# A change to a kernel

A Trainium2 kernel in raw Bass. Each change is traced through the code before it is run; then its result is given, and at the end why.

## The inputs

From the reference program:

~~~python
kernel_name = 'mk_lm_tower_d1_tok_ids256_r4_e03eda'
~~~

The reference program's inputs, by name, type and shape:

~~~text
x: int32 [4, 512]
mask_BSS_b0_1: bool [4, 512, 512]
fside_BSS_rel_dist: float32 [4, 512, 512]
L0_tok_atom_embed: float32 [100, 64]
L0_tok_neighbor_embed: float32 [100, 64]
L0_tok_w_rd: float32 [64]
L0_tok_w1: float32 [128, 64]
L0_tok_b1: float32 [64]
L0_tok_gamma: float32 [64]
L0_tok_beta: float32 [64]
L0_tok_w2: float32 [64, 64]
L0_tok_b2: float32 [64]
L0_attn_pos_phases: float32 [4096, 32]
L0_attn_window_deltas: float32 [5]
L0_attn_mc_w: float32 [64, 64]
L0_attn_mc_b: float32 [64]
L0_attn_hop_w1: float32 [96, 64]
L0_attn_hop_b1: float32 [64]
L0_attn_hop_w2: float32 [64, 132]
L0_attn_hop_b2: float32 [132]
L0_attn_cpe_w: float32 [64, 32]
L0_attn_cpe_b: float32 [32]
L0_attn_ve_w: float32 [64, 64]
L0_attn_ve_b: float32 [64]
L0_attn_kce_w: float32 [64, 64]
L0_attn_kce_b: float32 [64]
L0_attn_ksk_w1: float32 [128, 64]
L0_attn_ksk_b1: float32 [64]
L0_attn_ksk_w2: float32 [64, 32]
L0_attn_ksk_b2: float32 [32]
L0_attn_sg_w1: float32 [64, 32]
L0_attn_sg_b1: float32 [32]
L0_attn_sg_w2: float32 [32, 1]
L0_attn_sg_b2: float32 [1]
L0_attn_ln_g: float32 [64]
L0_attn_ln_b: float32 [64]
L0_attn_out_w: float32 [64, 64]
L0_attn_out_b: float32 [64]
L0_ffn_Wg: float32 [64, 8]
L0_ffn_bg: float32 [8]
L0_ffn_W1: float32 [8, 64, 128]
L0_ffn_b1: float32 [8, 128]
L0_ffn_W2: float32 [8, 128, 64]
L0_ffn_b2: float32 [8, 64]
~~~

## The kernel

This version passes the check below. Parts that the changes do not touch are left out, as marked.

~~~python
from contextlib import ExitStack
import numpy as np
import concourse.bass as bass
from concourse import mybir
F32 = mybir.dt.float32
F32R = mybir.dt.float32r
U8 = mybir.dt.uint8
I8 = mybir.dt.int8
I32 = mybir.dt.int32
ALU = mybir.AluOpType
ACT = mybir.ActivationFunctionType
AX_X = mybir.AxisListType.X
P = 128
B, L, D = 4, 512, 64
NG, NH_ = 2, 2
NC = L // P
ATOMS = 100
PH, H, W = 32, 4, 5
E, HID = 8, 128
SGH = 32
EPS = 1e-5
BIG = 2.0 ** 100
PI = float(np.float32(np.pi))
TWO_PI = 6.283185
C1 = 6.28125
C2 = float(2 * np.pi - 6.28125)
ROUND = 1.5 * 2.0 ** 23
MASK_ROWS = 32
VK = 2 * (2 * D + PH)
EARLY = [("atom_T1", D + 1, ATOMS), ("neigh_T", D, ATOMS), ("w1a_b1", D + 1, D), ("w1b", D, D),
         ("w_rd", D, 1), ("part_id", P, 1), ("gamma", P, 1), ("beta", P, 1), ("w2_bd", P, P),
         ("b2_rows", P, D), ("ident", P, P), ("tri", P, P)]
FOLD = [("pp_tok", P, NC * PH), ("deltas", P, W), ("kce_T_bd", P, P), ("ksk1c_bd", P, P), ("ksk1c_dup", D, P),
        ("kce_b", D, 1), ("ksk_b1", P, 1), ("vk_bd", P, VK), ("vk_b", P, VK), ("ln_g", P, 1), ("out_bd", P, P),
        ("ln_b", D, P), ("out_w", D, D), ("out_b", P, D)]
LATE = [("pp_T", PH, L), ("hop1x_bd", P, P), ("hop1p", PH, P), ("hop_b1", P, 1), ("ksk1x_bd", P, P),
        ("sg1_bd", P, 2 * SGH), ("sg_b1", 2 * SGH, 1), ("sg2_bd", 2 * SGH, 2), ("sg_b2", P, 1),
        ("ksk2_bd", P, 2 * PH), ("ksk_b2", P, PH), ("hop2c_bd", P, 2 * P), ("hop_b2c", P, P),
        ("hop2w_bd", P, 2 * H), ("hop_b2w", P, H)]
FFN = [("wg", P, E), ("bg", P, E), ("e_w1", P, E * HID), ("e_w2", P, E * D), ("e_b2", P, D),
       ("tie", P, E), ("sel_hi", P, 1), ("sel_lo", P, 1)]
ORDER = ("T0 T0 T0 T1 T0 T1 T0 T1 T0 T0 T1 W0 T1 P0 T1 P0 T1 P0 Q0 P0 P0 Q0 P1 Q0 Q0 P1 Q0 Q0 Q0 Q0 P1 C0 "
         "P1 P1 C0 Q1 C0 Q1 C0 C0 Q1 C0 Q1 Q1 Q1 Q1 Q1 C0 C0 C0 C1 C1 C1 C1 C1 X0 C1 X0 C1 C1 C1 X0 X1 X0 "
         "X0 X1 X0 X0 X0 X0 X0 X0 X0 X0 X0 X0 X1 X0 X0 X1 X0 X0 X0 X0 X1 X1 X1 X0 X0 X0 X1 X1 X1 X1 X1 X1 "
         "X1 X1 X1 X1 X1 X1 X1 X1 X1 X1 X1").split()
def follow(stages):
    running = {}
    for name in ORDER:
        if name not in running:
            running[name] = stages[name[0]](int(name[1]))
        next(running[name])
def offsets(table):
    at, out = 0, {}
    for name, rows, cols in table:
        out[name] = (rows, at, at + cols)
        at += cols
    return out, at
def tower(nc, ids, dist, mask, early, folded, late, ffn, mrows, out):
    early_at, early_n = offsets(EARLY)
# ... lines 60 to 62 left out
    with ExitStack() as ctx:
        def sb(name, shape, dt=F32):
            return ctx.enter_context(nc.sbuf_tensor(name, shape, dt))
        def sem(name):
            return ctx.enter_context(nc.semaphore(name))
        bank = [ctx.enter_context(nc.psum_tensor(f"bank{i}", [P, 512], F32)) for i in range(8)]
# ... lines 69 to 72 left out
        def view(tile, table):
            return {k: tile[0:r, a:b] for k, (r, a, b) in table.items()}
        K = view(early_sb, early_at) | view(late_sb, late_at) | view(ffn_sb, ffn_at) | view(fold_sb, fold_at)
        ones = sb("ones", [P, 512])
# ... lines 77 to 85 left out
        row_bias = sb("row_bias", [P, D])
        NA = NC * PH + W
        ang = sb("ang", [P, NA])
        ang_n = sb("ang_n", [P, NA])
        ang_abs = sb("ang_abs", [P, NA])
        ang_sin = sb("ang_sin", [P, NA])
        ang_cos = sb("ang_cos", [P, NA])
        half_turn = sb("half_turn", [P, NC, PH])
        vk_mean = sb("vk_mean", [P, 4])
        d_exp = sb("d_exp", [P, W])
        w1hi = sb("w1hi", [P, E * HID], F32R)
        w1lo = sb("w1lo", [D + MASK_ROWS, E * HID], F32R)
        w2hl = sb("w2hl", [P, E, 2 * D], F32R)
        eb2 = sb("eb2", [D + MASK_ROWS, 2 * D], F32R)
        onehot = sb("onehot", [ATOMS, B * L])
        neigh = sb("neigh", [P, B, NC, D])
        dist_sb = sb("dist_sb", [P, B, NC, L])
        mask_in = sb("mask_in", [P, B, NC, L // 4], I32)
        mask_sb = mask_in[:, :, :, :].bitcast(U8)
        sq = sb("sq", [P, 8, D + 1])
        sq_c = sb("sq_c", [P, 8, D + 1])
        h = sb("h", [P, NG, NC, NH_, D])
        hc = sb("hc", [P, NC, NH_, D])
        x = sb("x", [P, NG, NC, NH_, D])
        st_sum = sb("st_sum", [P, 8])
# ... lines 111 to 117 left out
        rs_y = sb("rs_y", [P, 40])
        proj = sb("proj", [P, 5, L])
        x_t, cx, hop_g, ksk_g, sg_g = [proj[0:n, i] for i, n in enumerate((P, P, P, P, 2 * SGH))]
        vk = sb("vk", [P, NG, NC, VK])
        vk_flat = vk[:, 1].rearrange("p c k -> p (c k)")
# ... lines 123 to 152 left out
        h3 = sb("h3", [P, NG, NC, NH_, D])
        xhl = sb("xhl", [P, 8, 2 * D + D // 2], F32R)
        x2 = hc
        xp1 = [sb(f"xp1_{g}", [P, 8 * P], F32R) for g in range(NG)]
        xp2 = [sb(f"xp2_{g}", [D + MASK_ROWS, 8 * P], F32R) for g in range(NG)]
        score = sb("score", [P, 8, E])
        sel = sb("sel", [P, 8, E])
        sel2 = sb("sel2", [P, 8, E])
        best = sb("best", [P, 8])
        mask_flat = mask_in[:, :, :, :].rearrange("p b c l -> p (b c l)").bitcast(F32)
        mrow_in = mask_flat[0:D + MASK_ROWS, 0:1024]
        mrow_lo = mask_flat[0:D + MASK_ROWS, 1024:2048]
        hid = proj[:, 0:3]
        y_t = proj[:, 3:5]
        hid_hi = sb("hid_hi", [P, 3, 512], F32R)
        hid_lo = sb("hid_lo", [P, 3, 512], F32R)
        early_in, ids_in, fold_in, late_in, ffn_in = [sem(n + "_in") for n in ("early", "ids", "fold", "late", "ffn")]
        dist_in = [sem(f"dist_in{b}") for b in range(B)]
        stored = sem("stored")
        dve_step, pool_step = sem("dve_step"), sem("pool_step")
        names = """ones_set w1_centred tables_mm tables_set onehot_set neigh_mm neigh_set zeros_set diag_off
            dist_masked h1_mm h1_copied h1t_mm h1_sq h1_norm hn_mm f_set h2_mm h_set x_centred x_sq x_set
            trig_abs trig_set kang_set fold_mm fold_set fused_set
            xt_mm xt_set cx_set hop_mm hop_set sg_mm sg_set vk_mm vk_set z_mm zg_set tg_set ksk_mm ksk_set
            center_mm center_set center_tanh st_mm st_set kq_tanh st_tanh gate_set gate_mm gate_read
            w_pre w_exp at_arg at_set kph_abs_set k_feat th_set tha_set sin_set cos_set q_sum phi_set mag_set th_shifted q_cos q_sin
            ktr_mm ktr_set qtr_mm qtr_set s_mm s_masked state_mm state_set out_mm comb_copied comb_sq values_set th_base gcr_set stored_q
            cct_mm cct_set attn_mm h3_set hx_set
            x2_centred x2_sq xhl_set xp1_mm xp1_set score_mm score_read mask_set xp2_mm xp2_set w1_hi w1_lo
            hid_mm hid_set hi_set lo_dve lo_pool w2_hi w2_lo y_mm y_copied yt_mm y_set""".split()
        S = {n: sem(n) for n in names}
        hid_bank = (0, 1, 3)
        def low_part(at):
            on_dve = [n for n in range(at + 1) if n % 3 != 2]
            return ("lo_dve", len(on_dve)) if at in on_dve else ("lo_pool", at + 1 - len(on_dve))
        x_bank = (0, 4)
        block = ctx.enter_context(nc.Block())
        def v8(t):
            return t.rearrange("p c f d -> p (c f) d")
        def bc(t, n):
            return t.unsqueeze(2).broadcast_to([P, t.shape[1], n])
        def rows_bc(t, n):
            return t.unsqueeze(1).broadcast_to([P, n, t.shape[1]])
        def b3(i):
            return bank[i][:, :].rearrange("p (t d) -> p t d", d=D)
        def pair(t, c):
            return t[:, c, :, :].rearrange("p f d -> p (f d)")
        def flat(t):
            return t.rearrange("p a b -> p (a b)")
        def values(g):
            return vk[:, g, :, 2 * D:4 * D].rearrange("p c (f d) -> p c f d", d=D)
        @block.sync
        def _(sp):
            sp.dma_start(early_sb[:, :], early).then_inc(early_in, 16)
            sp.dma_start(ids_sb, ids.broadcast_to([ATOMS, B * L])).then_inc(ids_in, 16)
            def load(b):
                sp.dma_start(mask_in[:, b], mask[b].rearrange("(c p) j -> p c j", p=P)).then_inc(dist_in[b], 16)
                sp.dma_start(dist_sb[:, b], dist[b].rearrange("(c p) j -> p c j", p=P)).then_inc(dist_in[b], 16)
            load(0)
            load(1)
            sp.dma_start(fold_sb[:, :], folded).then_inc(fold_in, 16)
            load(2)
            load(3)
            sp.dma_start(late_sb[:, :], late).then_inc(late_in, 16)
            sp.dma_start(ffn_sb[:, :], ffn).then_inc(ffn_in, 16)
            sp.wait_ge(S["dist_masked"], 2 * B)
            sp.dma_start(mrow_in[D:D + MASK_ROWS, :], mrows).then_inc(ffn_in, 16)
            for g in range(NG):
                for k in range(2):
                    sp.wait_ge(S["y_set"], 2 * g + k + 1)
                    for f in range(NH_):
                        sp.dma_start(out[2 * g + f, 2 * k * P:(2 * k + 2) * P].rearrange("(c p) d -> p c d", p=P),
                                     h[:, g, 2 * k:2 * k + 2, f]).then_inc(stored, 16)
            sp.wait_ge(stored, 2 * 16 * B)
        @block.gpsimd
        def _(pool):
            nc.gpsimd.memset(zeros[:, :], 0.0).then_inc(S["zeros_set"], 1)
            nc.gpsimd.memset(ones[:, :], 1.0).then_inc(S["ones_set"], 1)
            nc.gpsimd.memset(half_pi[:, :], PI / 2).then_inc(S["ones_set"], 1)
            nc.gpsimd.memset(sq[:, :, D:D + 1], EPS).then_inc(S["ones_set"], 1)
            nc.gpsimd.memset(sq_c[:, :, D:D + 1], EPS).then_inc(S["ones_set"], 1)
            nc.gpsimd.iota(invpos[:, :], [[1, L]], base=1, channel_multiplier=0,
                           allow_small_or_imprecise_dtypes=True).then_inc(S["ones_set"], 1)
            nc.gpsimd.memset(xhl[:, :, 2 * D + 16:2 * D + 18].bitcast(F32), 1.0).then_inc(S["ones_set"], 1)
            nc.gpsimd.memset(xhl[:, :, 2 * D + 18:].bitcast(F32), 0.0).then_inc(S["ones_set"], 1)
            def token(g):
                for f in range(NH_):
                    b = 2 * g + f
                    pool.wait_ge(dist_in[b], 32)
                    for c in range(NC):
                        diag = mask_sb[:, b, c, c * P:(c + 1) * P].bitcast(I8)
                        nc.gpsimd.affine_select(out=diag, in_=diag, compare_op=ALU.not_equal, fill=0.0, base=0,
                                                pattern=[[-1, P]], channel_multiplier=1).then_inc(S["diag_off"], 1)
                    yield
# ... lines 247 to 250 left out
                if g == 0:
                    pool.wait_ge(S["trig_set"], 2)
                    for n in range(NG):
                        for f in range(NH_):
                            for k, trig in ((0, ang_cos), (1, ang_sin)):
                                dst = feat[:, n, 1, :, k * PH:(k + 1) * PH].rearrange("p (c f) q -> p c f q", f=2)[:, :, f]
                                nc.gpsimd.tensor_copy(dst, trig[:, 0:NC * PH].rearrange("p (c q) -> p c q", q=PH)
                                                      ).then_inc(S["kang_set"], 1)
                yield
            def project(g):
                yield
                pool.wait_ge(S["fused_set"], 1)
                pool.wait_ge(S["x_set"], g + 1)
                pool.wait_ge(S["xt_mm"], g + 1)
                nc.gpsimd.tensor_tensor(v8(x[:, g]), v8(h[:, g]), v8(x[:, g]), ALU.add).then_inc(pool_step, 1)
                pool.wait_ge(pool_step, g + 1)
                nc.gpsimd.tensor_tensor(v8(x[:, g]), v8(x[:, g]), rows_bc(row_bias[:, :], 8),
                                        ALU.add).then_inc(S["hx_set"], 1)
                yield
                yield
                pool.wait_ge(S["vk_set"], NC * (g + 1))
                pool.wait_ge(S["gate_set"], g + 1)
                gate2 = gate[:, g].rearrange("p (c f) -> p c f", f=2).unsqueeze(3).broadcast_to([P, NC, NH_, D])
                nc.gpsimd.tensor_tensor(values(g), values(g), gate2, ALU.mult).then_inc(S["values_set"], 1)
                yield
                yield
            def queries(g):
                yield
                pool.wait_ge(S["center_tanh"], 2 * g + 2)
                if g:
                    pool.wait_ge(S["sin_set"], 2 * g)
                    pool.wait_ge(S["tha_set"], 2 * g)
                nc.gpsimd.tensor_tensor(th[:].rearrange("p (c f) (h q) -> p c (f h) q", f=2, q=PH),
                                        t_c[:, g].rearrange("p (c f) (h q) -> p c (f h) q", f=2, q=PH),
                                        half_turn[:].unsqueeze(2).broadcast_to([P, NC, 2 * H, PH]),
# ... lines 286 to 288 left out
                yield
                pool.wait_ge(S["k_feat"], 2 * g + 1)
                pool.wait_ge(S["gcr_set"], g + 1)
                stored_q = feat[:, g, 0, :, D:P]
                nc.gpsimd.tensor_tensor(stored_q, stored_q, bc(gcr[:, g], D), ALU.mult).then_inc(S["stored_q"], 1)
                pool.wait_ge(S["phi_set"], g + 1)
                t3 = th[:, 4:8].rearrange("p t (h q) -> p (t h) q", q=PH)
                pool.wait_ge(S["th_base"], g + 1)
                nc.gpsimd.tensor_tensor(t3, t3, bc(phi[:, 16:32], PH), ALU.add).then_inc(S["th_shifted"], 1)
                yield
                yield
                for k in range(2):
                    pool.wait_ge(S["cos_set"], 2 * g + k + 1)
                    q3 = q_sc[:, 0, 4 * k:4 * k + 4].rearrange("p t (h q) -> p (t h) q", q=PH)
                    pool.wait_ge(S["mag_set"], g + 1)
                    nc.gpsimd.tensor_tensor(q3, q3, bc(mag[:, 16 * k:16 * k + 16], PH), ALU.mult).then_inc(S["q_cos"], 1)
                    yield
            def chunks(g):
                for _ in range(9):
                    yield
            def weights(g):
                pool.wait_ge(ffn_in, 32)
                pool.wait_ge(S["w1_hi"], 2)
                nc.gpsimd.tensor_tensor(w1lo[0:D, :], K["e_w1"][0:D, :], w1hi[:].bitcast(F32)[0:D, :],
                                        ALU.subtract).then_inc(S["w1_lo"], 1)
                pool.wait_ge(S["w2_hi"], 2)
                nc.gpsimd.tensor_tensor(w2hl[:, :, D:2 * D], K["e_w2"].rearrange("p (e d) -> p e d", d=D),
                                        w2hl[:, :, 0:D].bitcast(F32), ALU.subtract).then_inc(S["w2_lo"], 1)
                mr = slice(D, D + MASK_ROWS)
                pool.wait_ge(S["w2_lo"], 1)
                nc.gpsimd.tensor_tensor(eb2[mr, D:2 * D], K["e_b2"][mr, :], eb2[mr, 0:D].bitcast(F32),
                                        ALU.subtract).then_inc(S["w2_lo"], 1)
                pool.wait_ge(S["w2_lo"], 2)
                yield
            def experts(g):
                yield
                yield
                yield
                yield
                for n in range(-1, 18):
                    if 0 <= n < 16 and low_part(16 * g + n)[0] == "lo_pool":
                        at = 16 * g + n
                        pool.wait_ge(S["hi_set"], at + 1)
                        if at >= 3:
                            pool.wait_ge(S["y_mm"], at - 2)
                        nc.gpsimd.tensor_tensor(hid_lo[:, at % 3], hid[:, at % 3], hid_hi[:, at % 3].bitcast(F32),
                                                ALU.subtract).then_inc(S["lo_pool"], 1)
                    yield
                yield
            follow({"T": token, "P": project, "Q": queries, "C": chunks, "W": weights, "X": experts})
        @block.scalar
        def _(act):
            def token(g):
                act.wait_ge(S["neigh_mm"], g + 1)
                nc.scalar.copy(neigh[:, 2 * g:2 * g + 2].rearrange("p b c d -> p (b c) d"),
                               b3(5 if g == 0 else 7)).then_inc(S["neigh_set"], 1)
                yield
                yield
                act.wait_ge(S["h1_mm"], 2 * g + 2)
                if g:
                    act.wait_ge(S["h1t_mm"], g)
                nc.scalar.copy(h1_t[:, :], bank[4][:, :]).then_inc(S["h1_copied"], 1)
                yield
                act.wait_ge(S["h1t_mm"], g + 1)
# ... lines 353 to 372 left out
            def project(g):
                act.wait_ge(late_in, 16)
                act.wait_ge(S["xt_mm"], g + 1)
                if g:
                    act.wait_ge(S["vk_mm"], NC * g)
                    act.wait_ge(S["ksk_mm"], g)
                nc.scalar.copy(x_t[:, :], bank[0][:, :]).then_inc(S["xt_set"], 1)
                yield
                act.wait_ge(S["hop_mm"], g + 1)
                if g:
                    act.wait_ge(S["center_mm"], 2 * g)
                nc.scalar.activation(hop_g[:, :], bank[1][:, :], ACT.Gelu, bias=K["hop_b1"]).then_inc(S["hop_set"], 1)
                act.wait_ge(S["sg_mm"], g + 1)
                nc.scalar.activation(sg_g[:, :], bank[2][0:2 * SGH, :], ACT.Gelu,
                                     bias=K["sg_b1"]).then_inc(S["sg_set"], 1)
                yield
                act.wait_ge(S["ksk_mm"], g + 1)
                act.wait_ge(S["fold_set"], 1)
                if g:
                    act.wait_ge(S["st_mm"], g)
                nc.scalar.activation(ksk_g[:, :], bank[2][:, :], ACT.Gelu,
                                     bias=ksk_bias[:, :]).then_inc(S["ksk_set"], 1)
                act.wait_ge(S["zg_set"], g + 1)
# ... lines 396 to 408 left out
            def queries(g):
# ... lines 410 to 414 left out
                for k in range(2):
                    for n, src, bias, scale in ((3, kph[:, g, k], None, TWO_PI / 2), (2, kph_abs[:, k], half_pi, -TWO_PI / 2)):
                        ins = nc.scalar.activation(feat[:, g, k, :, n * PH:(n + 1) * PH], src, ACT.Sin, scale=scale,
                                                   **({"bias": bias[:, :]} if bias is not None else {}))
                    ins.then_inc(S["k_feat"], 1)
                yield
# ... lines 421 to 435 left out
            def chunks(g):
                for k in range(2):
                    act.wait_ge(S["ktr_mm"], 2 * g + k + 1)
                    if g:
                        act.wait_ge(S["out_mm"], NC * g)
                    nc.scalar.copy(k_t[:, 2 * k:2 * k + 2].rearrange("p c f i -> p (c f i)"),
                                   bank[4 + k][:, :]).then_inc(S["ktr_set"], 1)
                yield
                for k in range(2):
                    act.wait_ge(S["qtr_mm"], 2 * g + k + 1)
                    nc.scalar.copy(q_t[:, 2 * k:2 * k + 2].rearrange("p c f i -> p (c f i)"),
                                   bank[6 + k][:, :]).then_inc(S["qtr_set"], 1)
                yield
# ... lines 449 to 452 left out
                act.wait_ge(S["out_mm"], NC * (g + 1))
                if g:
                    act.wait_ge(S["h3_set"], g)
                nc.scalar.activation(sq_c[:, :, 0:D], b3(7), ACT.Square, scale=D ** -0.5).then_inc(S["comb_sq"], 1)
                nc.scalar.copy(comb[:].rearrange("p c f d -> p (c f d)"), bank[7][:, :]).then_inc(S["comb_copied"], 1)
                yield
                act.wait_ge(S["cct_mm"], g + 1)
                nc.scalar.copy(cc_t[:, :], bank[4][:, :]).then_inc(S["cct_set"], 1)
                yield
                yield
            def weights(g):
                act.wait_ge(ffn_in, 32)
                nc.scalar.copy(w1hi[:, :], K["e_w1"]).then_inc(S["w1_hi"], 1)
                nc.scalar.copy(w1lo[D:D + MASK_ROWS, :], mrow_in[D:D + MASK_ROWS, :]).then_inc(S["w1_hi"], 1)
                nc.scalar.copy(w2hl[:, :, 0:D], K["e_w2"].rearrange("p (e d) -> p e d", d=D)).then_inc(S["w2_hi"], 1)
                nc.scalar.copy(eb2[D:D + MASK_ROWS, 0:D], K["e_b2"][D:D + MASK_ROWS, :]).then_inc(S["w2_hi"], 1)
                yield
            def experts(g):
                act.wait_ge(S["x2_centred"], g + 1)
                nc.scalar.activation(sq[:, :, 0:D], v8(x2[:]), ACT.Square, scale=D ** -0.5).then_inc(S["x2_sq"], 1)
                yield
                yield
                for k in range(2):
                    act.wait_ge(S["xp1_mm"], 2 * g + k + 1)
                    nc.scalar.copy(xp1[g][:, 512 * k:512 * k + 512], bank[x_bank[g] + k][:, :]).then_inc(S["xp1_set"], 1)
                yield
                for k in range(2):
                    act.wait_ge(S["xp2_mm"], 2 * g + k + 1)
                    nc.scalar.copy(xp2[g][:, 512 * k:512 * k + 512], bank[x_bank[g] + k][0:D + MASK_ROWS, :]).then_inc(S["xp2_set"], 1)
                yield
                def copy_y(k):
                    act.wait_ge(S["y_mm"], 16 * g + 8 * k + 8)
                    if g:
                        act.wait_ge(S["yt_mm"], k + 1)
                    nc.scalar.copy(y_t[:, k], bank[2][:, :]).then_inc(S["y_copied"], 1)
                for n in range(19):
                    if n == 11:
                        copy_y(0)
                    if n < 16:
                        at = 16 * g + n
                        act.wait_ge(S["hid_mm"], at + 1)
                        if at >= 3:
                            name, count = low_part(at - 3)
                            act.wait_ge(S[name], count)
                        nc.scalar.activation(hid[:, at % 3], bank[hid_bank[(16 * g + n) % 3]][:, :], ACT.Gelu).then_inc(S["hid_set"], 1)
                    yield
                copy_y(1)
                yield
            follow({"T": token, "P": project, "Q": queries, "C": chunks, "W": weights, "X": experts})
        @block.tensor
        def _(pe):
            ident = K["ident"]
            def fold():
                pe.wait_ge(fold_in, 16)
                nc.tensor.matmul(bank[3][:, 0:P], K["kce_T_bd"], K["ksk1c_bd"], start=True, stop=True)
                nc.tensor.matmul(bank[3][:, P:P + 1], K["ksk1c_dup"], K["kce_b"], start=True, stop=True)
                nc.tensor.matmul(bank[3][:, P + 64:P + 64 + D], K["ln_b"], K["out_w"], start=True,
                                 stop=True).then_inc(S["fold_mm"], 1)
            def token(g):
# ... lines 512 to 518 left out
                for t in range(8):
                    at = (8 * g + t) * P
                    mm = nc.tensor.matmul(b3(5 if g == 0 else 7)[:, t], onehot[:, at:at + P], tables[:, D:2 * D],
                                          start=True, stop=True)
                mm.then_inc(S["neigh_mm"], 1)
                yield
                for f in range(NH_):
                    b = 2 * g + f
                    rows = bank[4][f * D:(f + 1) * D, :]
                    if f == 0:
                        pe.wait_ge(S["neigh_set"], g + 1)
                        if g:
                            pe.wait_ge(S["h1_copied"], g)
                    nc.tensor.matmul(rows, tables[:, 0:D], onehot[:, b * L:(b + 1) * L], start=True, stop=False)
                    for j in range(NC):
                        if j % 2 == 0:
                            pe.wait_ge(S["dist_masked"], 2 * b + j // 2 + 1)
                        mm = nc.tensor.matmul(rows, neigh[:, b, j], dist_sb[:, b, j], start=False, stop=(j == NC - 1))
                    mm.then_inc(S["h1_mm"], 1)
                    if f == 0:
# ... lines 539 to 549 left out
                pe.wait_ge(S["h1_norm"], g + 1)
                pe.wait_ge(S["f_set"], g) if g else pe.wait_ge(S["neigh_set"], 2)
                for c in range(NC):
                    mm = nc.tensor.transpose(bank[7][:, c * P:(c + 1) * P], pair(hn, c), ident)
# ... lines 554 to 564 left out
            def project(g):
# ... lines 566 to 576 left out
                nc.tensor.matmul(bank[1][:, :], K["hop1x_bd"], x_t[:, :], start=True, stop=False)
                nc.tensor.matmul(bank[1][:, :], K["hop1p"], K["pp_T"], start=False, stop=True).then_inc(S["hop_mm"], 1)
                if g:
                    pe.wait_ge(S["center_set"], 2 * g)
# ... lines 581 to 583 left out
                def joint(c, i):
                    nc.tensor.matmul(bank[i][:, 0:VK], x_t[:, c * P:(c + 1) * P], K["vk_bd"], start=True,
                                     stop=True).then_inc(S["vk_mm"], 1)
# ... lines 587 to 599 left out
                pe.wait_ge(S["cx_set"], g + 1)
                nc.tensor.matmul(bank[2][:, :], wk_bd[:, :], cx[:, :], start=False, stop=True).then_inc(S["ksk_mm"], 1)
                for c, i in ((2, 3), (3, 0)):
                    pe.wait_ge(S["vk_set"], NC * g + c - 1)
                    joint(c, i)
                yield
                def center(k, i):
                    for c in (0, 1):
                        mm = nc.tensor.matmul(bank[i][:, c * 256:(c + 1) * 256],
                                              hop_g[:, (2 * k + c) * P:(2 * k + c + 1) * P], K["hop2c_bd"],
                                              start=True, stop=True)
                    mm.then_inc(S["center_mm"], 1)
# ... lines 612 to 629 left out
            def queries(g):
                for _ in range(8):
                    yield
            def chunks(g):
                pe.wait_ge(S["k_feat"], 2 * g + 2)
                pe.wait_ge(S["kang_set"], 8)
                if g == 0:
                    pe.wait_ge(S["h_set"], NG)
                pe.wait_ge(S["h3_set"], g) if g else pe.wait_ge(S["h1_copied"], NG)
                if g:
                    pe.wait_ge(S["cct_set"], g)
# ... lines 641 to 672 left out
                def chunk_state(c):
                    pe.wait_ge(S["state_set"], 3 * g + c) if c else pe.wait_ge(S["qtr_set"], 2 * g + 1)
                    if c == 0:
                        pe.wait_ge(S["values_set"], g + 1)
                    nc.tensor.matmul(bank[6][0:D, 0:P], feat[:, g, 1, 2 * c, 0:D], vk[:, g, c, 0:P], start=True, stop=True)
                    for f in range(NH_):
                        mm = nc.tensor.matmul(bank[6][D:P, f * D:(f + 1) * D], feat[:, g, 1, 2 * c + f, D:P],
                                              values(g)[:, c, f], start=True, stop=True)
                    mm.then_inc(S["state_mm"], 1)
# ... lines 682 to 716 left out
            def weights(g):
                yield
            def experts(g):
# ... lines 720 to 740 left out
                for n in range(2):
                    for t in range(4):
                        mm = nc.tensor.transpose(bank[i + n][0:D + MASK_ROWS, t * P:(t + 1) * P],
                                                 f32[:, 4 * n + t, D:2 * D + MASK_ROWS], ident)
                    mm.then_inc(S["xp2_mm"], 1)
                yield
# ... lines 747 to 751 left out
                def hidden(n):
                    k, e = n // E, n % E
                    if n >= 3 or g:
                        pe.wait_ge(S["hid_set"], 16 * g + n - 2)
                    o = bank[hid_bank[(16 * g + n) % 3]][:, :]
                    toks = slice(k * 512, (k + 1) * 512)
                    nc.tensor.matmul(o, w1hi[:, e * HID:(e + 1) * HID], xp1[g][:, toks], start=True, stop=False)
                    nc.tensor.matmul(o, w1lo[:, e * HID:(e + 1) * HID], xp2[g][:, toks], start=False,
                                     stop=True).then_inc(S["hid_mm"], 1)
                def back(n):
                    k, e = n // E, n % E
                    at = 16 * g + n
                    if e == 0:
                        if g or k:
                            pe.wait_ge(S["y_copied"], 2 * g + k)
                        pe.wait_ge(S["w2_lo"], 2)
                        nc.tensor.matmul(bank[2][:, :], eb2[D:D + MASK_ROWS, :],
                                         xp2[g][D:D + MASK_ROWS, k * 512:(k + 1) * 512], start=True, stop=False)
                    pe.wait_ge(S["hi_set"], at + 1)
                    if e < E - 1:
                        nc.tensor.matmul(bank[2][:, :], w2hl[:, e], hid_hi[:, at % 3], start=False, stop=False)
                    name, count = low_part(at)
                    pe.wait_ge(S[name], count)
                    mm = nc.tensor.matmul(bank[2][0:D, :], w2hl[:, e, 0:D], hid_lo[:, at % 3], start=False, stop=False)
                    if e == E - 1:
                        mm = nc.tensor.matmul(bank[2][:, :], w2hl[:, e], hid_hi[:, at % 3], start=False, stop=True)
                    mm.then_inc(S["y_mm"], 1)
                def turn(k):
                    pe.wait_ge(S["y_copied"], 2 * g + k + 1)
                    if g:
                        pe.wait_ge(S["y_set"], 1 + k)
                    for c in range(4):
                        mm = nc.tensor.transpose(bank[6 + k][:, c * P:(c + 1) * P], y_t[:, k, c * P:(c + 1) * P], ident)
                    mm.then_inc(S["yt_mm"], 1)
                for n in range(19):
                    if n < 16:
                        hidden(n)
                    if n >= 3:
                        back(n - 3)
                    if n == 12:
                        turn(0)
                    yield
                turn(1)
                yield
            follow({"T": token, "P": project, "Q": queries, "C": chunks, "W": weights, "X": experts})
        @block.vector
        def _(dve):
            steps = [0]
            def link(ins):
                steps[0] += 1
                ins.then_inc(dve_step, 1)
                dve.wait_ge(dve_step, steps[0])
            def magnitude(dst, src):
                return nc.vector.tensor_scalar(dst.bitcast(I32), src.bitcast(I32), 0x7FFFFFFF, None, ALU.bitwise_and)
            def rsqrt(out_ap, n, source=rs_v):
                v, a, u, y = source[:, 0:n], rs_a[:, 0:n], rs_u[:, 0:n], rs_y[:, 0:n]
                link(nc.vector.tensor_scalar(y.bitcast(I32), v.bitcast(I32), -0.5, float(0x5F3759DF), ALU.mult, ALU.add))
                link(nc.vector.tensor_tensor(a, y, y, ALU.mult))
                link(nc.vector.tensor_tensor(u, a, v, ALU.mult))
                link(nc.vector.tensor_scalar(a, u, 0.375, -1.25, ALU.mult, ALU.add))
                link(nc.vector.tensor_tensor(a, a, u, ALU.mult))
                link(nc.vector.scalar_tensor_tensor(out=y, in0=a, scalar=1.875, in1=y, op0=ALU.add, op1=ALU.mult))
                link(nc.vector.tensor_tensor(a, y, y, ALU.mult))
                link(nc.vector.scalar_tensor_tensor(out=a, in0=a, scalar=-0.5, in1=v, op0=ALU.mult, op1=ALU.mult))
                link(nc.vector.scalar_tensor_tensor(out=out_ap, in0=a, scalar=1.5, in1=y, op0=ALU.add, op1=ALU.mult))
            def variance(squares):
                link(nc.vector.tensor_reduce(rs_v[:, 0:8], squares[:, :, :], AX_X, ALU.add))
            def centre(dst, src, done):
                link(nc.vector.tensor_reduce(st_sum[:, :], src, AX_X, ALU.add))
                nc.vector.scalar_tensor_tensor(out=dst, in0=bc(st_sum[:, :], D), scalar=-1.0 / D, in1=src,
                                               op0=ALU.mult, op1=ALU.add).then_inc(S[done], 1)
# ... lines 823 to 839 left out
            def mask_batch(b):
                dve.wait_ge(dist_in[b], 32)
                dve.wait_ge(S["diag_off"], NC * (b + 1))
                dve.wait_ge(S["zeros_set"], 1)
                link(nc.vector.tensor_scalar(mask_in[:, b], mask_in[:, b], 0x01010101, None, ALU.bitwise_xor))
                for k in range(2):
                    rows = slice(2 * k, 2 * k + 2)
                    nc.vector.copy_predicated(dist_sb[:, b, rows], mask_sb[:, b, rows],
                                              rows_bc(zeros[:, :], 2)).then_inc(S["dist_masked"], 1)
# ... lines 849 to 864 left out
            def folded_weights():
                for wide in (K["vk_bd"], K["vk_b"]):
                    blocks = wide[:, 0:4 * D].rearrange("p (k d) -> p k d", d=D)
                    link(nc.vector.tensor_reduce(vk_mean[:, :], blocks, AX_X, ALU.add))
                    link(nc.vector.tensor_scalar(vk_mean[:, :], vk_mean[:, :], -1.0 / D, None, ALU.mult))
                    link(nc.vector.tensor_tensor(blocks, blocks, bc(vk_mean[:, :], D), ALU.add))
                nc.vector.tensor_scalar(outw_g[:, :], K["out_bd"], K["ln_g"], None, ALU.mult)
                dve.wait_ge(S["fold_mm"], 1)
                nc.vector.tensor_tensor(row_bias[:, :], bank[3][:, P + 64:P + 64 + D], K["out_b"],
                                        ALU.add).then_inc(S["fused_set"], 1)
                nc.vector.tensor_tensor(ksk_bias[:, :], bank[3][:, P:P + 1], K["ksk_b1"], ALU.add)
                nc.vector.tensor_copy(wk_bd[:, :], bank[3][:, 0:P]).then_inc(S["fold_set"], 1)
# ... lines 877 to 912 left out
                def joint(c, i):
                    dve.wait_ge(S["vk_mm"], NC * g + c + 1)
                    nc.vector.tensor_tensor(vk[:, g, c], bank[i][:, 0:VK], K["vk_b"], ALU.add).then_inc(S["vk_set"], 1)
# ... lines 916 to 938 left out
            def queries(g):
# ... lines 940 to 987 left out
                for k in range(2):
# ... lines 989 to 996 left out
                    link(nc.vector.tensor_scalar(thn[:, tiles], th[:, tiles], 2 * ROUND, 2 * ROUND, ALU.add, ALU.subtract))
                    nc.vector.tensor_tensor(th[:, tiles], th[:, tiles], thn[:, tiles], ALU.subtract).then_inc(S["th_set"], 1)
                    dve.wait_ge(S["th_set"], 2 * g + k + 1)
                    magnitude(thn[:, tiles], th[:, tiles]).then_inc(S["tha_set"], 1)
# ... lines 1001 to 1022 left out
                def masked(c):
                    at = g * NC + c
                    for k in range(2):
                        dve.wait_ge(S["s_mm"], 2 * at + k + 1)
                        if at >= 2:
                            dve.wait_ge(S["out_mm"], at - 1)
                        nc.vector.tensor_tensor(s_m[:, c % 2, k], bank[4 + k][:, 0:2 * P].rearrange("p (f l) -> p f l", f=2),
                                                tri2, ALU.mult).then_inc(S["s_masked"], 1)
                def chunk_state(c):
                    dve.wait_ge(S["state_mm"], 3 * g + c + 1)
                    if c == 0:
                        if g:
                            dve.wait_ge(S["out_mm"], NC * g)
                        nc.vector.tensor_copy(state[:, 0], bank[6][:, 0:P]).then_inc(S["state_set"], 1)
                    else:
                        dve.wait_ge(S["state_set"], 3 * g + c)
                        nc.vector.tensor_tensor(state[:, c], bank[6][:, 0:P], state[:, c - 1],
                                                ALU.add).then_inc(S["state_set"], 1)
# ... lines 1041 to 1058 left out
            def weights(g):
                dve.wait_ge(ffn_in, 32)
                dve.wait_ge(S["w1_hi"], 2)
                mr = slice(D, D + MASK_ROWS)
                link(nc.vector.tensor_tensor(mrow_lo[mr, :], mrow_in[mr, :], w1lo[mr, :].bitcast(F32), ALU.subtract))
                link(nc.vector.tensor_scalar(mrow_lo[mr, :], mrow_lo[mr, :], K["sel_lo"][mr, :], None, ALU.mult))
                nc.vector.scalar_tensor_tensor(out=w1lo[mr, :], in0=w1lo[mr, :].bitcast(F32), scalar=K["sel_hi"][mr, :],
                                               in1=mrow_lo[mr, :], op0=ALU.mult, op1=ALU.add).then_inc(S["w1_lo"], 1)
                yield
            def experts(g):
                dve.wait_ge(S["h3_set"], g + 1)
                centre(v8(x2[:]), v8(h3[:, g]), "x2_centred")
                yield
                dve.wait_ge(S["x2_sq"], g + 1)
                variance(sq)
                rsqrt(st_r[:, :], 8)
                link(nc.vector.tensor_tensor(v8(x2[:]), v8(x2[:]), bc(st_r[:, :], D), ALU.mult))
                if g:
                    dve.wait_ge(S["xp2_mm"], 2 * g)
                link(nc.vector.tensor_copy(xhl[:, :, D:2 * D], v8(x2[:])))
                nc.vector.tensor_tensor(xhl[:, :, 0:D], v8(x2[:]), xhl[:, :, D:2 * D].bitcast(F32),
                                        ALU.subtract).then_inc(S["xhl_set"], 1)
                yield
                dve.wait_ge(S["score_mm"], g + 1)
                nc.vector.tensor_tensor(score[:], bank[x_bank[g] + 3][:, 0:64].rearrange("p (t e) -> p t e", e=E),
                                        rows_bc(K["bg"], 8), ALU.add).then_inc(S["score_read"], 1)
                dve.wait_ge(S["score_read"], g + 1)
                chosen = [sel, sel2]
                for k in range(2):
                    link(nc.vector.tensor_reduce(best[:, :], score[:], AX_X, ALU.max))
                    link(nc.vector.tensor_tensor(chosen[k][:], score[:], bc(best[:, :], E), ALU.is_equal))
                    link(nc.vector.tensor_tensor(chosen[k][:], chosen[k][:], rows_bc(K["tie"], 8), ALU.mult))
                    link(nc.vector.tensor_reduce(best[:, :], chosen[k][:], AX_X, ALU.max))
                    link(nc.vector.tensor_tensor(chosen[k][:], rows_bc(K["tie"], 8), bc(best[:, :], E), ALU.is_equal))
                    if k == 0:
                        link(nc.vector.scalar_tensor_tensor(out=score[:], in0=sel[:], scalar=-3.0e38, in1=score[:],
                                                            op0=ALU.mult, op1=ALU.add))
                link(nc.vector.tensor_tensor(xhl[:, :, 2 * D + E:2 * D + 2 * E], sel[:], sel2[:], ALU.add))
                nc.vector.tensor_scalar(xhl[:, :, 2 * D:2 * D + E], xhl[:, :, 2 * D + E:2 * D + 2 * E].bitcast(F32), -1.0,
                                        1.0, ALU.mult, ALU.add).then_inc(S["mask_set"], 1)
                yield
                yield
                def output(k):
                    dve.wait_ge(S["yt_mm"], 2 * g + k + 1)
                    yt = bank[6 + k][:, :].rearrange("p (c j d) -> p j c d", j=2, d=D)
                    tiles = slice(4 * k, 4 * k + 4)
                    link(nc.vector.tensor_tensor(v8(h[:, g])[:, tiles], yt[:, 1], v8(h3[:, g])[:, tiles], ALU.add))
                    nc.vector.tensor_tensor(v8(h[:, g])[:, tiles], yt[:, 0], v8(h[:, g])[:, tiles],
                                            ALU.add).then_inc(S["y_set"], 1)
                for n in range(-1, 18):
                    at = 16 * g + n
                    if 0 <= n < 16:
                        dve.wait_ge(S["hid_set"], at + 1)
                        if at >= 3:
                            dve.wait_ge(S["y_mm"], at - 2)
                        nc.vector.tensor_copy(hid_hi[:, at % 3], hid[:, at % 3]).then_inc(S["hi_set"], 1)
                    if 0 <= n < 16 and low_part(at)[0] == "lo_dve":
                        dve.wait_ge(S["hi_set"], at + 1)
                        nc.vector.tensor_tensor(hid_lo[:, at % 3], hid[:, at % 3], hid_hi[:, at % 3].bitcast(F32),
                                                ALU.subtract).then_inc(S["lo_dve"], 1)
                    if n == 12:
                        output(0)
                    yield
                output(1)
                yield
            follow({"T": token, "P": project, "Q": queries, "C": chunks, "W": weights, "X": experts})
def kernel(x, mask_BSS_b0_1, fside_BSS_rel_dist, L0_tok_atom_embed, L0_tok_neighbor_embed, L0_tok_w_rd, L0_tok_w1,
           L0_tok_b1, L0_tok_gamma, L0_tok_beta, L0_tok_w2, L0_tok_b2, L0_attn_pos_phases, L0_attn_window_deltas,
           L0_attn_mc_w, L0_attn_mc_b, L0_attn_hop_w1, L0_attn_hop_b1, L0_attn_hop_w2, L0_attn_hop_b2, L0_attn_cpe_w,
           L0_attn_cpe_b, L0_attn_ve_w, L0_attn_ve_b, L0_attn_kce_w, L0_attn_kce_b, L0_attn_ksk_w1, L0_attn_ksk_b1,
           L0_attn_ksk_w2, L0_attn_ksk_b2, L0_attn_sg_w1, L0_attn_sg_b1, L0_attn_sg_w2, L0_attn_sg_b2, L0_attn_ln_g,
           L0_attn_ln_b, L0_attn_out_w, L0_attn_out_b, L0_ffn_Wg, L0_ffn_bg, L0_ffn_W1, L0_ffn_b1, L0_ffn_W2, L0_ffn_b2):
# ... lines 1131 to 1134 left out
    row = lambda t: np.tile(arr(t)[None, :], (P, 1))
    col = lambda t, n=1: np.tile(arr(t).reshape(-1), n)[:, None]
    def bd(w):
        w = arr(w)
        o = np.zeros((2 * w.shape[0], 2 * w.shape[1]), f)
        o[:w.shape[0], :w.shape[1]] = w
        o[w.shape[0]:, w.shape[1]:] = w
        return o
    def pack(table, parts):
        at, n = offsets(table)
        o = np.zeros((P, n), f)
        for name, (rows, a, b) in at.items():
            o[:rows, a:b] = parts[name]
        return o
    w1, ksk1, hop1 = arr(L0_tok_w1), arr(L0_attn_ksk_w1), arr(L0_attn_hop_w1)
    hop2 = arr(L0_attn_hop_w2).reshape(D, H, PH + 1)
# ... lines 1151 to 1160 left out
    parts = {
# ... lines 1162 to 1173 left out
        "ln_g": col(L0_attn_ln_g, 2), "out_bd": bd(L0_attn_out_w), "ln_b": np.tile(col(L0_attn_ln_b), (1, P)),
        "out_w": arr(L0_attn_out_w), "out_b": row(L0_attn_out_b)}
    folded, late = pack(FOLD, parts), pack(LATE, parts)
    e_w1 = arr(L0_ffn_W1).transpose(1, 0, 2).reshape(D, E * HID)
    e_b2 = np.zeros((P, D), f)
    e_b2[D + E:D + 2 * E] = arr(L0_ffn_b2)
    which = np.arange(P)[:, None]
    ffn = pack(FFN, {
        "wg": np.tile(arr(L0_ffn_Wg), (2, 1)), "bg": row(L0_ffn_bg), "e_w1": np.tile(e_w1, (2, 1)),
        "e_w2": arr(L0_ffn_W2).transpose(1, 0, 2).reshape(HID, E * D), "e_b2": e_b2,
        "tie": np.tile(np.arange(E, 0, -1, dtype=f)[None, :], (P, 1)),
# ... lines 1185 to 1193 left out
    args = [nc.dram_tensor(f"in_{k}", a.shape, mybir.dt.from_np(a.dtype), kind="ExternalInput").ap()
            for k, a in arrays.items()]
    out = nc.dram_tensor("out", (B, L, D), F32, kind="ExternalOutput").ap()
# ... lines 1197 to 1200 left out
~~~

## The check

Each version is built for the chip and then run in the instruction-level simulator with its race detector on. The run must end, and the outputs must be finite and agree with the reference within bounds. A version can fail by a data race, a semaphore race, a deadlock, NaN or inf, wrong values, a read of memory that it has not written, or a refusal by the build. The simulator fills memory that was never written with NaN and refuses most reads of bytes that still belong to an earlier tile.

## Change 1, to the kernel above

~~~diff
--- before.py
+++ after.py
@@ -26,6 +26,7 @@
 C2 = float(2 * np.pi - 6.28125)
 ROUND = 1.5 * 2.0 ** 23
 MASK_ROWS = 32
+HB = 4
 VK = 2 * (2 * D + PH)
 EARLY = [("atom_T1", D + 1, ATOMS), ("neigh_T", D, ATOMS), ("w1a_b1", D + 1, D), ("w1b", D, D),
          ("w_rd", D, 1), ("part_id", P, 1), ("gamma", P, 1), ("beta", P, 1), ("w2_bd", P, P),
@@ -95,7 +96,6 @@
         d_exp = sb("d_exp", [P, W])
         w1hi = sb("w1hi", [P, E * HID], F32R)
         w1lo = sb("w1lo", [D + MASK_ROWS, E * HID], F32R)
-        w2hl = sb("w2hl", [P, E, 2 * D], F32R)
         eb2 = sb("eb2", [D + MASK_ROWS, 2 * D], F32R)
         onehot = sb("onehot", [ATOMS, B * L])
         neigh = sb("neigh", [P, B, NC, D])
@@ -162,10 +162,8 @@
         mask_flat = mask_in[:, :, :, :].rearrange("p b c l -> p (b c l)").bitcast(F32)
         mrow_in = mask_flat[0:D + MASK_ROWS, 0:1024]
         mrow_lo = mask_flat[0:D + MASK_ROWS, 1024:2048]
-        hid = proj[:, 0:3]
+        hid = sb("hid", [P, HB, 512])
         y_t = proj[:, 3:5]
-        hid_hi = sb("hid_hi", [P, 3, 512], F32R)
-        hid_lo = sb("hid_lo", [P, 3, 512], F32R)
         early_in, ids_in, fold_in, late_in, ffn_in = [sem(n + "_in") for n in ("early", "ids", "fold", "late", "ffn")]
         dist_in = [sem(f"dist_in{b}") for b in range(B)]
         stored = sem("stored")
@@ -179,12 +177,9 @@
             ktr_mm ktr_set qtr_mm qtr_set s_mm s_masked state_mm state_set out_mm comb_copied comb_sq values_set th_base gcr_set stored_q
             cct_mm cct_set attn_mm h3_set hx_set
             x2_centred x2_sq xhl_set xp1_mm xp1_set score_mm score_read mask_set xp2_mm xp2_set w1_hi w1_lo
-            hid_mm hid_set hi_set lo_dve lo_pool w2_hi w2_lo y_mm y_copied yt_mm y_set""".split()
+            hid_mm hid_set b2_hi b2_lo y_mm y_copied yt_mm y_set""".split()
         S = {n: sem(n) for n in names}
         hid_bank = (0, 1, 3)
-        def low_part(at):
-            on_dve = [n for n in range(at + 1) if n % 3 != 2]
-            return ("lo_dve", len(on_dve)) if at in on_dve else ("lo_pool", at + 1 - len(on_dve))
         x_bank = (0, 4)
         block = ctx.enter_context(nc.Block())
         def v8(t):
@@ -308,33 +303,23 @@
                     yield
             def weights(g):
                 pool.wait_ge(ffn_in, 32)
+                mr = slice(D, D + MASK_ROWS)
+                pool.wait_ge(S["kang_set"], 8)
+                pool.wait_ge(S["b2_hi"], 1)
+                nc.gpsimd.tensor_tensor(eb2[mr, D:2 * D], K["e_b2"][mr, :], eb2[mr, 0:D].bitcast(F32),
+                                        ALU.subtract).then_inc(S["b2_lo"], 1)
                 pool.wait_ge(S["w1_hi"], 2)
+                pool.wait_ge(S["b2_lo"], 1)
                 nc.gpsimd.tensor_tensor(w1lo[0:D, :], K["e_w1"][0:D, :], w1hi[:].bitcast(F32)[0:D, :],
                                         ALU.subtract).then_inc(S["w1_lo"], 1)
-                pool.wait_ge(S["w2_hi"], 2)
-                nc.gpsimd.tensor_tensor(w2hl[:, :, D:2 * D], K["e_w2"].rearrange("p (e d) -> p e d", d=D),
-                                        w2hl[:, :, 0:D].bitcast(F32), ALU.subtract).then_inc(S["w2_lo"], 1)
-                mr = slice(D, D + MASK_ROWS)
-                pool.wait_ge(S["w2_lo"], 1)
-                nc.gpsimd.tensor_tensor(eb2[mr, D:2 * D], K["e_b2"][mr, :], eb2[mr, 0:D].bitcast(F32),
-                                        ALU.subtract).then_inc(S["w2_lo"], 1)
-                pool.wait_ge(S["w2_lo"], 2)
                 yield
             def experts(g):
                 yield
                 yield
                 yield
                 yield
-                for n in range(-1, 18):
-                    if 0 <= n < 16 and low_part(16 * g + n)[0] == "lo_pool":
-                        at = 16 * g + n
-                        pool.wait_ge(S["hi_set"], at + 1)
-                        if at >= 3:
-                            pool.wait_ge(S["y_mm"], at - 2)
-                        nc.gpsimd.tensor_tensor(hid_lo[:, at % 3], hid[:, at % 3], hid_hi[:, at % 3].bitcast(F32),
-                                                ALU.subtract).then_inc(S["lo_pool"], 1)
+                for _ in range(20):
                     yield
-                yield
             follow({"T": token, "P": project, "Q": queries, "C": chunks, "W": weights, "X": experts})
         @block.scalar
         def _(act):
@@ -462,10 +447,9 @@
                 yield
             def weights(g):
                 act.wait_ge(ffn_in, 32)
+                nc.scalar.copy(eb2[D:D + MASK_ROWS, 0:D], K["e_b2"][D:D + MASK_ROWS, :]).then_inc(S["b2_hi"], 1)
                 nc.scalar.copy(w1hi[:, :], K["e_w1"]).then_inc(S["w1_hi"], 1)
                 nc.scalar.copy(w1lo[D:D + MASK_ROWS, :], mrow_in[D:D + MASK_ROWS, :]).then_inc(S["w1_hi"], 1)
-                nc.scalar.copy(w2hl[:, :, 0:D], K["e_w2"].rearrange("p (e d) -> p e d", d=D)).then_inc(S["w2_hi"], 1)
-                nc.scalar.copy(eb2[D:D + MASK_ROWS, 0:D], K["e_b2"][D:D + MASK_ROWS, :]).then_inc(S["w2_hi"], 1)
                 yield
             def experts(g):
                 act.wait_ge(S["x2_centred"], g + 1)
@@ -481,20 +465,19 @@
                     nc.scalar.copy(xp2[g][:, 512 * k:512 * k + 512], bank[x_bank[g] + k][0:D + MASK_ROWS, :]).then_inc(S["xp2_set"], 1)
                 yield
                 def copy_y(k):
-                    act.wait_ge(S["y_mm"], 16 * g + 8 * k + 8)
+                    act.wait_ge(S["y_mm"], 8 * g + 4 * k + 4)
                     if g:
                         act.wait_ge(S["yt_mm"], k + 1)
                     nc.scalar.copy(y_t[:, k], bank[2][:, :]).then_inc(S["y_copied"], 1)
                 for n in range(19):
-                    if n == 11:
+                    if n == 10:
                         copy_y(0)
                     if n < 16:
                         at = 16 * g + n
                         act.wait_ge(S["hid_mm"], at + 1)
-                        if at >= 3:
-                            name, count = low_part(at - 3)
-                            act.wait_ge(S[name], count)
-                        nc.scalar.activation(hid[:, at % 3], bank[hid_bank[(16 * g + n) % 3]][:, :], ACT.Gelu).then_inc(S["hid_set"], 1)
+                        if at >= HB:
+                            act.wait_ge(S["y_mm"], (at - HB) // 2 + 1)
+                        nc.scalar.activation(hid[:, at % HB], bank[hid_bank[at % 3]][:, :], ACT.Gelu).then_inc(S["hid_set"], 1)
                     yield
                 copy_y(1)
                 yield
@@ -764,17 +747,13 @@
                     if e == 0:
                         if g or k:
                             pe.wait_ge(S["y_copied"], 2 * g + k)
-                        pe.wait_ge(S["w2_lo"], 2)
+                        pe.wait_ge(S["b2_lo"], 1)
                         nc.tensor.matmul(bank[2][:, :], eb2[D:D + MASK_ROWS, :],
                                          xp2[g][D:D + MASK_ROWS, k * 512:(k + 1) * 512], start=True, stop=False)
-                    pe.wait_ge(S["hi_set"], at + 1)
-                    if e < E - 1:
-                        nc.tensor.matmul(bank[2][:, :], w2hl[:, e], hid_hi[:, at % 3], start=False, stop=False)
-                    name, count = low_part(at)
-                    pe.wait_ge(S[name], count)
-                    mm = nc.tensor.matmul(bank[2][0:D, :], w2hl[:, e, 0:D], hid_lo[:, at % 3], start=False, stop=False)
-                    if e == E - 1:
-                        mm = nc.tensor.matmul(bank[2][:, :], w2hl[:, e], hid_hi[:, at % 3], start=False, stop=True)
+                    pe.wait_ge(S["hid_set"], at + 2)
+                    for j in range(2):
+                        mm = nc.tensor.matmul(bank[2][j * D:(j + 1) * D, :], K["e_w2"][:, (e + j) * D:(e + j + 1) * D],
+                                              hid[:, (at + j) % HB], start=False, stop=(e == E - 2))
                     mm.then_inc(S["y_mm"], 1)
                 def turn(k):
                     pe.wait_ge(S["y_copied"], 2 * g + k + 1)
@@ -786,7 +765,7 @@
                 for n in range(19):
                     if n < 16:
                         hidden(n)
-                    if n >= 3:
+                    if n >= 3 and n % 2:
                         back(n - 3)
                     if n == 12:
                         turn(0)
@@ -1106,16 +1085,6 @@
                     nc.vector.tensor_tensor(v8(h[:, g])[:, tiles], yt[:, 0], v8(h[:, g])[:, tiles],
                                             ALU.add).then_inc(S["y_set"], 1)
                 for n in range(-1, 18):
-                    at = 16 * g + n
-                    if 0 <= n < 16:
-                        dve.wait_ge(S["hid_set"], at + 1)
-                        if at >= 3:
-                            dve.wait_ge(S["y_mm"], at - 2)
-                        nc.vector.tensor_copy(hid_hi[:, at % 3], hid[:, at % 3]).then_inc(S["hi_set"], 1)
-                    if 0 <= n < 16 and low_part(at)[0] == "lo_dve":
-                        dve.wait_ge(S["hi_set"], at + 1)
-                        nc.vector.tensor_tensor(hid_lo[:, at % 3], hid[:, at % 3], hid_hi[:, at % 3].bitcast(F32),
-                                                ALU.subtract).then_inc(S["lo_dve"], 1)
                     if n == 12:
                         output(0)
                     yield
~~~

### Trace

1. The hunks, in order.
 - `HB = 4` is a new constant.
 - `w2hl` goes. `hid` leaves `proj[:, 0:3]` for its own `[P, HB, 512]` F32 tile. `hid_hi` and `hid_lo` go.
 - Semaphores `hi_set lo_dve lo_pool w2_hi w2_lo` go, `b2_hi b2_lo` come, and `low_part` goes.
 - Pool `weights`: a wait on `kang_set`, the `eb2` low part first, then `w1lo`; the `w2hl` subtraction goes. Pool `experts` is only yields.
 - Scalar `weights`: the `eb2` copy comes first and the `w2hl` copy goes. `copy_y` has new `y_mm` counts and moves from n=11 to n=10. Gelu uses slot `at % HB` and waits on `y_mm`.
 - Tensor `back`: two fp32 matmuls per call into the halves of bank 2, called for odd n only.
 - Vector `experts`: the split of `hid` goes.

2. Space. Removed per partition: `w2hl` 8·128·4 = 4096 bytes, and `hid_hi` and `hid_lo` 6144 each, 16384 in all. Added: 4·512·4 = 8192. The total shrinks.

3. Yield counts against `ORDER`. X0 occurs 24 times and X1 24 times. Pool `experts` had 4 + 19 + 1 = 24 yields; it now has 4 + 20 = 24. Vector still has 19 loop yields, scalar still yields in each of its 19 trips, and the tensor loop still yields outside the `if`. No `next` runs out.

4. `y_mm` counting. `if n >= 3 and n % 2` gives n = 3, 5, ..., 17, so `back(0), back(2), ..., back(14)`: eight calls per group, one increment each. After `back(m)` the count is 8g + m/2 + 1. `copy_y(0)` waits for 8g+4, which `back(6)` meets; `copy_y(1)` waits for 8g+8, which `back(14)` meets. Both values are the last pair of their half (experts 6 and 7).

5. Is a `hid` slot overwritten before it is read? Gelu at `at` reuses the slot of `at - 4` and waits `(at - HB) // 2 + 1`. At 4: count 1, `back(0)` read slots 0 and 1. At 5: count 1, same pair. At 11: 7//2+1 = 4, `back(6)` read slots 2 and 3; slot 11%4 = 3. At 18: 14//2+1 = 8, `back(14)`; slot 2. At 31: 27//2+1 = 14, and group 1's `back(10)` (at 26, 27) gives 8+5+1 = 14. The increment sits on the second matmul only, but the Trainium skill's TensorEngine page says matmuls start and complete in program order, so it covers the first.

6. Is `hid` written before it is read? `pe.wait_ge(S["hid_set"], at + 2)` covers both indices at and at+1, since only the scalar engine increments `hid_set`, in order. `back(0)` needs 2, `back(14)` needs 16, group 1's `back(14)` needs 32. Closed.

7. Deadlock inside group 0. At tensor trip 3, `hidden(3)` needs `hid_set` 1 and `back(0)` needs 2; Gelus 0 and 1 wait only on `hid_mm`. At trip 9, `back(6)` needs `hid_set` 8; Gelu 7 needs `y_mm` 3//2+1 = 2, given by `back(2)` at trip 5. Scalar trip 10: `copy_y(0)` needs `y_mm` 4 from trip 9, with Gelus 0 to 9 already ahead of it. Tensor trip 11: `hidden(11)` needs `hid_set` 9, and `back(8)` needs `y_copied` 1 and `hid_set` 10. All are behind nothing circular. Trip 17 needs 16, and Gelu 15 needs `y_mm` 6, from trip 13.

8. Deadlock where the groups interleave. After 21 X0 segments (trip 16) come X1 segments 5, 6, 7, that is group 1 trips 0, 1, 2, and only then X0 trip 17 with `back(14)`. Gelus 16 and 17 need `y_mm` 7, from `back(12)` at trip 15. Gelu 18 needs `y_mm` 8, from `back(14)`, which stands on the tensor queue behind `hidden(2)` of group 1. That call waits `hid_set` 16+2-2 = 16, and `back(14)` also waits for 16; Gelu 15 is ahead of Gelu 18 on the scalar queue. So the tensor engine reaches `back(14)`, and Gelu 18 follows. Then `copy_y(1)` finds 8, and group 1's `back(0)` at trip 3 finds `y_copied` 2. No cycle.

9. Hidden banks. Gelu now reads `hid_bank[at % 3]`, the same index as before. `hidden` at waits `hid_set` at-2, which is Gelu at-3, the last reader of that bank. At 16 uses bank 1, last read by Gelu 13; the count waited for is 14. Closed.

10. Bank 2 accumulation. The `eb2` matmul has 128 output rows, 512 columns and `start=True`, so by the Trainium skill's PSUM page it clears and sets bits in all four quadrants. The new matmuls write rows 0:64 and 64:128, whole quadrants, with `start=False`, and so add. Even experts and the high bias land in rows 0:64, odd experts and the low bias in 64:128. `output` adds `yt[:, 1]` and `yt[:, 0]`, so the sum is all eight experts and the bias. Values stay right, with fp32 replacing a three-product split.

11. Operand legality. `K["e_w2"][:, (e+j)*D:(e+j+1)*D]` is [128, 64] and ends at 512 = E·D; `hid[:, slot]` is [128, 512]; both are F32. The output is one 2 KiB bank, at partition 0 or 64, positions that the page allows as column tiles. Both matmuls span all 128 rows, so no second row tile arises between them.

12. Who writes `e_w2` before the tensor engine reads it? The FFN load increments `ffn_in`, and pool passes `ffn_in` 32 before its `b2_lo` increment. The tensor engine waits `b2_lo` 1 at e == 0, ahead of every read. The full 32 needs both DMAs, so an early partial count cannot meet it.

13. The `weights` order. Scalar: `b2_hi`, then two `w1_hi`. Pool waits `b2_hi` 1, subtracts, then waits `w1_hi` 2 and its own `b2_lo` 1. `w1_lo` still gets one increment from pool and one from vector. The new wait `kang_set` 8 is on pool's own copies: 2·2·2 = 8 increments. All seven T0 entries precede W0 in `ORDER`, so the copies stand ahead on the same queue. The wait cannot block for ever through this edge.

14. Does removing the vector waits unorder anything? `output(k)` keeps `yt_mm`, the `xhl` rewrite keeps `xp2_mm`, and `score` keeps `score_mm`. `turn(0)` needs `y_copied`. The first bank 2 matmul stood ahead of the `hi_set` wait before, so it never leaned on that; it swaps one pool wait for another. The lines of `experts` left out (the waits just before `hidden`) are not judged.

15. `hid` no longer shares `proj` with `x_t`, `cx` and `hop_g`, so that hazard vanishes; `y_t` stays in `proj[:, 3:5]` with its write only later than `y_mm` 4.

16. Weighed: no fault found. The riskiest access is Gelu 18 overwriting slot 2 while group 0's last pair is pending; `act.wait_ge(S["y_mm"], (at - HB) // 2 + 1)` closes it, and the queue order in step 8 shows it is reachable. The forecast is that the version passes.

Verdict before the run: it passes the check (chance of passing: 88 in 100).

### Result

The version passed the check. It also gave the right result on a Trainium2 chip.

## Why change 1 passed

A near version failed with a data race:

~~~text
RaceCondition: Serialization hazard (Pool instruction with Q7 core 4 reading SBUF partitions 64-79 then Pool instruction with Q7 core 0 reading SBUF partitions 64-79): the earlier instruction is Pool instruction #37 and engine Pool is only synchronized with Pool instructions through #29 when the current instruction issues; two Q7 cores both reading, or both writing, the same 16 SBUF partitions at the same time can corrupt data and hang the Pool engine (seen on trn2 hardware). Make the Pool engine wait for the earlier instruction's completion before it issues the current one.
Earlier instruction:
[cut]
~~~

From that version to this one:

~~~diff
--- before.py
+++ after.py
@@ -304,11 +304,13 @@
             def weights(g):
                 pool.wait_ge(ffn_in, 32)
-                pool.wait_ge(S["w1_hi"], 2)
-                nc.gpsimd.tensor_tensor(w1lo[0:D, :], K["e_w1"][0:D, :], w1hi[:].bitcast(F32)[0:D, :],
-                                        ALU.subtract).then_inc(S["w1_lo"], 1)
                 mr = slice(D, D + MASK_ROWS)
+                pool.wait_ge(S["kang_set"], 8)
                 pool.wait_ge(S["b2_hi"], 1)
                 nc.gpsimd.tensor_tensor(eb2[mr, D:2 * D], K["e_b2"][mr, :], eb2[mr, 0:D].bitcast(F32),
                                         ALU.subtract).then_inc(S["b2_lo"], 1)
+                pool.wait_ge(S["w1_hi"], 2)
+                pool.wait_ge(S["b2_lo"], 1)
+                nc.gpsimd.tensor_tensor(w1lo[0:D, :], K["e_w1"][0:D, :], w1hi[:].bitcast(F32)[0:D, :],
+                                        ALU.subtract).then_inc(S["w1_lo"], 1)
                 yield
             def experts(g):
@@ -446,7 +448,7 @@
             def weights(g):
                 act.wait_ge(ffn_in, 32)
+                nc.scalar.copy(eb2[D:D + MASK_ROWS, 0:D], K["e_b2"][D:D + MASK_ROWS, :]).then_inc(S["b2_hi"], 1)
                 nc.scalar.copy(w1hi[:, :], K["e_w1"]).then_inc(S["w1_hi"], 1)
                 nc.scalar.copy(w1lo[D:D + MASK_ROWS, :], mrow_in[D:D + MASK_ROWS, :]).then_inc(S["w1_hi"], 1)
-                nc.scalar.copy(eb2[D:D + MASK_ROWS, 0:D], K["e_b2"][D:D + MASK_ROWS, :]).then_inc(S["b2_hi"], 1)
                 yield
             def experts(g):
~~~

The place most likely to break is the Pool `eb2` subtraction. Its operands start at partition 64, so cores 0 and 1 read partitions 64 to 95. The preceding full-width Pool instructions start at 0, so their core 4 reads 64 to 79. The message gives the rule: the Pool engine must wait for the earlier instruction before another core reads the same 16 partitions.

The passing version has `pool.wait_ge(S["kang_set"], 8)` before the subtraction; the near version lacks it. Instruction #37 is likely one of the last `kang_set` copies. It cannot be the `w1lo` subtraction, which covers partitions 0 to 63 and so uses only cores 0 to 3. The message says Pool was synchronized only through #29.

Before the change, `pool.wait_ge(S["w2_lo"], 1)` stood between the full-width `w2hl` subtraction and `eb2`. Removing `w2hl` removed that wait. On the other side, `pool.wait_ge(S["b2_lo"], 1)` now stands where `pool.wait_ge(S["w2_lo"], 2)` did, keeping later full-width Pool work off `eb2`'s partitions until it has finished.

The `hid` ring holds by the `y_mm` wait on every reuse after four slots.

The trace in hindsight. The forecast was right. Steps 5, 7 and 8 decided the `hid` ring, and their counts recompute. The gap is step 13: it tested the `kang_set` wait only for blocking ("cannot block for ever through this edge") and did not ask what it orders, so the Q7-core hazard at start partition 64 was missed. Step 14 asked about the removed vector waits but not about the removed Pool waits `w2_lo` 1 and 2. Step 16 named the `hid` slot as the riskiest access; the near run points to `eb2`. Step 8 leans on left-out lines of the tensor `experts`, which step 14 says it does not judge. The simulator result settles the deadlock and race doubts for the checker; the chip run gave the right result.

To carry over. When a change removes or reorders Pool instructions, check each Pool instruction whose operand starts at a partition other than 0 against its full-width Pool neighbours on both sides, and find the completion wait that separates them.
